# A change to a kernel

A Trainium2 kernel in Tile for eight cores. Each change is traced through the code before it is run; then its result is given, and at the end why.

## The inputs

From the reference program:

~~~python
kernel_name = 'mk_adj_preln_d1_adj_r2_a017d9'
_drawn_inputs = setup_float32
def setup_float32(seed: int=0):
    np.random.seed(seed)
    _w = jnp.asarray
    def _rec_inputs():
        import jax
        import jax.numpy as jnp
        _gk = jax.random.key(0)
        x = -0.0002928 + 1 * jax.random.normal(jax.random.fold_in(_gk, 1), (8192, 256), jnp.float32)
        _w = (1.0 + jnp.arange(8192, dtype=jnp.float32)) ** (-0.5)
        _w = _w / _w.mean()
        _pij = jnp.clip(0.000244141 * _w[:, None] * _w[None, :], 0.0, 1.0)
        _a = jax.random.uniform(jax.random.fold_in(_gk, 2), (8192, 8192)) < _pij
        _a = jnp.logical_or(_a, jnp.eye(8192, dtype=bool))
        _af = _a.astype(jnp.float32)
        _af = _af * jax.random.uniform(jax.random.fold_in(_gk, 3), (8192, 8192), jnp.float32, 0.05, 1)
        adj = _af
        return (x, adj)
    x, adj = _rec_inputs()
    def _L0_gnn_setup():
        import jax, jax.numpy as jnp
        import numpy as np
        EPS = 1e-08
        key = jax.random.key(0)
        k1, k2, k3, k4 = jax.random.split(key, 4)
        N, IN, OUT = (4096, 256, 256)
        x = jax.random.normal(k1, (N, IN), dtype=jnp.float32)
        adj = jax.random.uniform(k2, (N, N), dtype=jnp.float32)
        W = jax.random.normal(k3, (OUT, IN), dtype=jnp.float32) * (1.0 / np.sqrt(IN))
        b = jax.random.normal(k4, (OUT,), dtype=jnp.float32) * 0.01
        return {'x': x, 'adj': adj, 'W': W, 'b': b}
    _L0_gnn_all = _L0_gnn_setup()
    _L0_gnn_in = {k: v for k, v in _L0_gnn_all.items() if k in ('W', 'b')}
    del _L0_gnn_all
    return {'x': x, 'adj': adj, 'L0_gnn_W': _L0_gnn_in['W'], 'L0_gnn_b': _L0_gnn_in['b']}
def setup_float32(seed=0):
    import zlib
    import numpy as np
    out = dict(_drawn_inputs(seed))
    spreads = {}
    factors = {'L0_gnn_b': 7.393}
    for name, (base, spread) in spreads.items():
        noise = np.random.default_rng([zlib.crc32(name.encode()), seed]).standard_normal(out[name].shape)
        drawn = base * np.exp(spread * noise) if base else spread * noise
        out[name] = jnp.asarray(drawn.astype(out[name].dtype))
    for name, factor in factors.items():
        out[name] = (out[name] * factor).astype(out[name].dtype)
    return out
def setup_inputs():
    return {k: jnp.asarray(v).astype(jnp.bfloat16) for k, v in setup_float32(0).items()}
~~~

## The kernel

This version passes the check below.

~~~python
from concourse import mybir
import concourse.bass as bass
from concourse.masks import make_identity
from concourse.libnrt import ArmIdentity, PhysicalAddress
from concourse.replica_groups import get_dma_mask_from_physical
BF = mybir.dt.bfloat16
F32 = mybir.dt.float32
AF = mybir.ActivationFunctionType
ALU = mybir.AluOpType
ENG = mybir.EngineType
D = 256
NK = 8
NU = 16
GROUP = [list(range(8))]
ARMS = 128
PROMPT = (5, 6, 7, 8, 9)
NPE = 5
STEPS = [(u, None) for u in range(5)] + [(5, 0), (5, 1), (6, None), (7, 0), (7, 1), (8, 0), (9, 0), (8, 1), (9, 1),
                                         (10, None), (11, 0), (11, 1), (12, None), (13, 0), (13, 1), (14, None),
                                         (15, 0), (15, 1)]
FINAL = {u: s for s, (u, A) in enumerate(STEPS)}
PLACE = [(0, 0), (1, 0), (2, 0), (0, 0), (1, 0), (2, 0), (2, 1), (0, 0), (1, 0), (1, 1), (2, 0), (0, 0), (2, 1), (0, 1),
         (1, 0), (2, 0), (2, 1), (0, 0), (1, 0), (1, 1), (2, 0), (0, 0), (0, 1)]
DEFER = {4: 0, 6: 0}
SLOT = [0, 1, 2, 3, 4, 5, 6, 7, 8, 9, 10, 10, 11, 11, 11, 11]
PREP = {0: 0.9, 1: 0.6, 2: 0.3, 3: 0.6, 4: 0.3, 5: 0.6}
def input_shard_spec():
    rows = (("core_a", "core_b", "hbm"), None)
    return {"adj": rows, "x": rows}
def plan():
    load = [5.6, 9.2, 13.4, 17.3, 21.2, 23.5, 25.0, 28.9, 31.0, 32.7, 35.0, 36.9, 39.2, 41.5, 45.3, 47.5, 49.3, 53.0,
            54.9, 57.0, 60.8, 63.1, 64.7]
    t_z = [load[FINAL[u]] + (5.6 if u < NPE else 5.0 if u in PROMPT else 8.0) for u in range(NU)]
    t_z = [max(t_z[v] for v in range(NU) if SLOT[v] == SLOT[u]) for u in range(NU)]
    t_tr = {}
    for s, (u, A) in enumerate(STEPS):
        for half in range(2) if A is None else [A]:
            t_tr[u // 2, half] = load[s] + (2.8 if u < 2 else 1.7 if A == 0 else 2.3 if u < NPE else 3.5 if A is None else 3.5)
    events = [(load[FINAL[u]] + 0.95, 1.2, ("sum", u)) for u in range(NPE)]
    events += [(load[FINAL[u]] + 2.2, c, ("prep", u)) for u, c in PREP.items()]
    events.sort()
    todo = {m: list(range(NU)) for m in range(NK)}
    begun = set()
    items = [[] for _ in STEPS]
    t, s, c = 5.5, 0, 0.526
    while any(todo.values()):
        while s + 1 < len(STEPS) and load[s + 1] - 1.0 <= t and not any(e[2][1] <= STEPS[s][0] and FINAL[e[2][1]] <= s for e in events):
            s += 1
        if events and events[0][0] <= t + 0.5 * c:
            t0, cost, item = events.pop(0)
            items[s].append(item)
            t = max(t, t0) + cost
            continue
        best = None
        for m in range(NK):
            if not todo[m] or (m % 2 and m - 1 not in begun):
                continue
            u = todo[m][0]
            if t_tr[m, u // 8] > t or t_z[u] > t:
                continue
            left = len(todo[m]) if t < t_z[NU - 1] else 1000 - (m // 2 + 4 * (m % 2))
            if best is None or left > best[0]:
                best = (left, m, u)
        if best is None:
            if 0 < s <= FINAL[11]:
                items[s].append(None)
            t += 0.16
            continue
        _, m, u = best
        todo[m].pop(0)
        begun.add(m)
        items[s].append((m, u))
        t += c
    return items
def kernel(tc, ins, outs):
    nc = tc.nc
    adj, x, W, bvec = ins["adj"], ins["x"], ins["L0_gnn_W"], ins["L0_gnn_b"]
    out = outs[0]
    items = plan()
    pid = nc.sync.partition_id()
    phys = {ArmIdentity(k, n=ARMS).logical: k for k in range(ARMS)}
    with tc.sbuf_pool(name="res", bufs=1) as res, \
         tc.sbuf_pool(name="junkp", bufs=1) as junkp, \
         tc.sbuf_pool(name="work", bufs=2) as work, \
         tc.psum_pool(name="accp", bufs=1) as accp, \
         tc.psum_pool(name="psp", bufs=1) as psp, \
         tc.manual_schedule(engines={ENG.PE, ENG.DVE, ENG.Activation, ENG.SP, ENG.Pool}):
        prep_pool = tc.sbuf_pool(name="prep", bufs=1)
        prep = prep_pool.__enter__()
        adjT = [res.tile([128, 32, 128], F32, name=f"adjT{k}") for k in range(NK)]
        adjB = [t[:].bitcast(BF).rearrange("p b (i t) -> p b i t", t=2) for t in adjT]
        zr = [res.tile([128, 2, 2, D], BF, name=f"zr{u}") for u in range(NU)]
        natb = [res.tile([128, 2, 2048], BF, name=f"nat{i}") for i in range(3)]
        acc = [accp.tile([128, 2, D], F32, name=f"acc{m}") for m in range(4)]
        xh = [res.tile([128, 2, D], BF, name=f"x{h}") for h in range(4)]
        xs = [xh[k // 2][:, k % 2] for k in range(NK)]
        z0s = [res.tile([128, D], BF, name=f"z0_{k}") for k in range(NK)]
        dis = res.tile([128, NK], F32, name="dis")
        adj_q = adj[:, :].rearrange("i (a c) -> a i c", a=4)
        def load_step(s):
            (u, A), (j, half) = STEPS[s], PLACE[s]
            for I in range(2):
                rows = slice(64 * u + 32 * I, 64 * u + 32 * I + 32)
                if A is None:
                    for a in range(4):
                        nc.sync.dma_start(out=natb[j][32 * a:32 * a + 32, I], in_=adj[rows, 2048 * a:2048 * a + 2048])
                else:
                    for h in range(2):
                        c0, c1 = 1024 * h + 512 * A, 1024 * half + 512 * h
                        nc.sync.dma_start(out=natb[j][:, I, c1:c1 + 512], in_=adj_q[:, rows, c0:c0 + 512])
        x_v = x[:, :].rearrange("(h k p) d -> h p k d", p=128, k=2)
        w_nat = prep.tile([128, 2, D], BF, name="w_nat")
        b_bc = res.tile([128, D], BF, name="b_bc")
        nc.sync.dma_start(out=xh[0][:], in_=x_v[0])
        nc.scalar.dma_start(out=w_nat[:], in_=W[:, :].rearrange("(o p) d -> p o d", p=128))
        nc.scalar.dma_start(out=xh[1][:], in_=x_v[1])
        load_step(0)
        nc.sync.dma_start(out=xh[2][:], in_=x_v[2])
        load_step(1)
        nc.sync.dma_start(out=xh[3][:], in_=x_v[3])
        load_step(2)
        eps5 = res.tile([128, 1], F32, name="eps5")
        nc.vector.memset(eps5[:], 1e-5)
        eps8 = res.tile([128, 1], F32, name="eps8")
        nc.vector.memset(eps8[:], 1e-8)
        warm = res.tile([128, 1], F32, name="warm")
        nc.scalar.activation(warm[:], eps5[:], AF.Sqrt)
        ident = prep.tile([128, 128], BF, name="ident")
        make_identity(nc, ident[:])
        m32 = res.tile([128, 32], BF, name="m32")
        with nc.allow_low_precision(reason="zeros and ones"):
            nc.vector.tensor_reduce(m32[:], ident[:].rearrange("p (b i) -> p i b", b=4),
                                    axis=mybir.AxisListType.X, op=ALU.add)
        wT = prep.tile([128, 2, D], BF, name="wT")
        wps = psp.tile([128, 2, D], BF, name="tp")
        for ii in range(2):
            for o in range(2):
                nc.tensor.transpose(wps[:, ii, 128 * o:128 * o + 128], w_nat[:, o, 128 * ii:128 * ii + 128], ident[:])
        nc.scalar.copy(wT[:], wps[:])
        rstd = [res.tile([128, 2], F32, name=f"rstd{p}") for p in range(4)]
        mv = res.tile([128, 2, 2], F32, name="mv")
        st = res.tile([128, 2, 6], F32, name="st")
        nm = [res.tile([128, 2], F32, name=f"nm{p}") for p in range(4)]
        sv = [res.tile([128, 2], F32, name=f"sv{p}") for p in range(4)]
        ys, tps, yTs, zps = {}, {}, {}, {}
        def junk_act(n, rows=slice(0, 128)):
            return junkp.tile([128, 2048], mybir.dt.uint8, name="ja")[rows, 0:n]
        def prep_n(p, j):
            nc.scalar.activation(junk_act(D), xh[p][:, j], AF.Copy, scale=-1.0 / D, accum_out=nm[p][:, j:j + 1])
        def prep_v(p, j):
            nc.scalar.activation(junk_act(D), xh[p][:, j], AF.Square, bias=nm[p][:, j:j + 1],
                                 accum_out=sv[p][:, j:j + 1])
        def prep_q(p):
            nc.scalar.activation(rstd[p][:], sv[p][:], AF.Sqrt, bias=eps5[:], scale=1.0 / D)
        def prep_r(p):
            nc.vector.reciprocal(rstd[p][:], rstd[p][:])
        def prep_y(p, j):
            k = 2 * p + j
            ys[k] = prep.tile([128, D], BF, name="y", bufs=4)
            if p:
                nc.scalar.activation(ys[k][:], xs[k], AF.Relu, bias=nm[p][:, j:j + 1])
            else:
                nc.vector.tensor_scalar(ys[k][:], xs[k], mv[:, j, 0:1], 0.0, op0=ALU.subtract, op1=ALU.max)
        def prep_t(p):
            tp = tps[p] = psp.tile([128, 2, 2, 128], BF, name="tp")
            for j in range(2):
                for ii in range(2):
                    nc.tensor.transpose(tp[:, j, ii], ys[2 * p + j][:, 128 * ii:128 * ii + 128], ident[:])
        def prep_c(p):
            yTs[p] = prep.tile([128, 2, 2, 128], BF, name="yT")
            nc.scalar.copy(yTs[p][:], tps[p][:])
        def prep_m(p):
            zps[p] = psp.tile([128, 2, D], F32, name=f"zp{p % 2}")
            for j in range(2):
                for ii in range(2):
                    nc.tensor.matmul(zps[p][:, j], lhsT=yTs[p][:, j, ii], rhs=wT[:, ii], start=ii == 0, stop=ii == 1)
        def prep_z(k):
            nc.scalar.activation(z0s[k][:], zps[k // 2][:, k % 2], AF.Copy, scale=rstd[k // 2][:, k % 2:k % 2 + 1])
        for j in range(2):
            nc.vector.bn_stats(st[:, j], xs[j])
        for j in range(2):
            nc.vector.bn_aggr(mv[:, j], st[:, j])
        for j in range(2):
            prep_y(0, j)
        nc.scalar.activation(rstd[0][:], mv[:, :, 1], AF.Sqrt, bias=eps5[:], scale=1.0)
        prep_r(0)
        prep_t(0)
        prep_c(0)
        for j in range(2):
            prep_n(1, j)
            prep_v(1, j)
        for j in range(2):
            prep_y(1, j)
        dve_fill = {1: [(prep_r, 1)], 3: [(prep_r, 2)], 4: [(prep_r, 3)]}
        pe_fill = {0: [(prep_m, 0), (prep_t, 1)], 1: [(prep_m, 1)], 2: [(prep_t, 2)], 3: [(prep_m, 2)], 4: [(prep_t, 3)],
                   5: [(prep_m, 3)]}
        stats = {p: [(f, p, j) for f in (prep_n, prep_v) for j in range(2)] for p in range(2, 4)}
        relus = {p: [(prep_y, p, j) for j in range(2)] for p in range(2, 4)}
        act_fill = {0: [(prep_z, 1), (prep_q, 1), (prep_c, 1)], 1: stats[2] + relus[2] + [(prep_q, 2)],
                    2: [(prep_z, 2), (prep_z, 3), (prep_c, 2)] + stats[3],
                    3: relus[3] + [(prep_q, 3), (prep_z, 4), (prep_z, 5)], 4: [(prep_c, 3)], 9: [(prep_z, 6)],
                    11: [(prep_z, 7)]}
        parts = [res.tile([128, 2, 2], F32, name=f"parts{i}") for i in range(6)]
        for ps in parts:
            nc.gpsimd.memset(ps[:], 0.0)
        def run(table, u):
            for f, *args in table.get(u, []):
                f(*args)
        idle = acc[3][:, 0]
        started = [False] * NK
        def unit_product(m, u):
            bank = acc[m // 2]
            for b in range(2):
                for t in range(2):
                    st_ = (m % 2 == 0) and not started[m]
                    started[m] = True
                    nc.tensor.matmul(bank[:, m % 2], lhsT=adjB[m][:, 2 * u + b, :, t], rhs=zr[u][:, b, t],
                                     start=st_, stop=u == NU - 1 and b == 1 and t == 1, skip_group_check=True)
        gats = {}
        split = {u for u, A in STEPS if A is not None}
        def parts_of(u):
            return parts[u % 4] if u in split else parts[4 + u % 2]
        sqs = {}
        rs = psp.tile([128, D], F32, name="rs")
        deg5 = res.tile([128, 1], F32, name="deg5")
        def sum_rows(u):
            for c in range(0, 2048, D):
                for I in range(2):
                    r0 = 64 * (u % 2) + 32 * I
                    nc.tensor.matmul(rs[r0:r0 + 32], lhsT=m32[:], rhs=natb[PLACE[FINAL[u]][0]][:, I, c:c + D],
                                     start=c == 0, stop=c == 2048 - D, skip_group_check=True)
        def gather(u):
            ps = parts_of(u)
            gat = gats[u] = work.tile([32, 4, 4], F32, name="gat")
            eng = nc.vector if u in PROMPT else nc.gpsimd
            for q in range(4):
                eng.tensor_copy(gat[:, q], ps[32 * q:32 * q + 32].rearrange("p i j -> p (i j)"))
        def root(u):
            if u < NPE:
                rows = slice(64 * (u % 2), 64 * (u % 2) + 64)
                nc.scalar.activation(junk_act(D, rows), rs[rows], AF.Copy, accum_out=deg5[rows])
                sq = sqs[u] = work.tile([128, 1], F32, name="sq")
                nc.scalar.activation(sq[rows], deg5[rows], AF.Sqrt, bias=eps8[rows], scale=1.0)
            else:
                deg = work.tile([32, 2], F32, name="deg")
                nc.vector.tensor_reduce(deg[:], gats[u][:].rearrange("p q (i j) -> p i q j", i=2),
                                        axis=mybir.AxisListType.XY, op=ALU.add)
                sq = sqs[u] = work.tile([32, 2], F32, name="sq2")
                nc.scalar.activation(sq[:], deg[:], AF.Sqrt, bias=eps8[0:32], scale=1.0)
        def invert(u):
            k, b0 = u // 2, 64 * (u % 2)
            if u < NPE:
                nc.vector.reciprocal(dis[b0:b0 + 64, k:k + 1], sqs[u][b0:b0 + 64])
            else:
                for I in range(2):
                    nc.vector.reciprocal(dis[b0 + 32 * I:b0 + 32 * I + 32, k:k + 1], sqs[u][:, I:I + 1])
        with tc.collective(replica_groups=GROUP, shared_outs=[z[:] for z in zr], sems=SLOT[-1] + 2) as cc:
            sems = cc.sems
            def send(u):
                k, b0 = u // 2, 64 * (u % 2)
                z = z0s[k]
                nc.vector.tensor_scalar(z[b0:b0 + 64], z0s[k][b0:b0 + 64], dis[b0:b0 + 64, k:k + 1], None,
                                        op0=ALU.mult)
                for t in range(2):
                    n = cc.remote_dma_broadcast_einops(
                        zr[u][:, :, t], z[b0 + t:b0 + 64:2], remote_sem=sems[SLOT[u]], local_sem=sems[-1],
                        repeat="R (b q) f -> S (R q) b f", sizes=dict(q=16))
                if u == NU - 1 or SLOT[u] != SLOT[u + 1]:
                    mine = [v for v in range(NU) if SLOT[v] == SLOT[u]]
                    cc.wait_inc(sems[SLOT[u]], 2 * len(mine) * n, acquire=[zr[v][:] for v in mine])
            def freed_by(s):
                whole = STEPS[s][1] is None
                return max((FINAL[STEPS[r][0]] if STEPS[r][0] < NPE else r for r in range(s) if PLACE[r][0] == PLACE[s][0] and
                            (whole or STEPS[r][1] is None or PLACE[r] == PLACE[s])), default=-1)
            pending, loaded = None, 3
            for _ in range(10):
                nc.tensor.matmul(idle, lhsT=ident[:], rhs=xs[0], start=True, stop=True, skip_group_check=True)
            for s, (u, A) in enumerate(STEPS):
                k, h = u // 2, u % 2
                j, half = PLACE[s]
                nat, ps = natb[j], parts_of(u)
                def act_sum(I, i, c0, c1):
                    nc.scalar.activation(junk_act(c1 - c0), nat[:, I, c0:c1], AF.Copy, accum_out=ps[:, I, i:i + 1])
                def dve_sum(I, i, c0, c1):
                    jd = junkp.tile([128, 1024], BF, name="jd")
                    nc.vector.tensor_scalar(jd[:, 0:c1 - c0], nat[:, I, c0:c1], 1.0, None, op0=ALU.mult, op1=ALU.add,
                                            accum_out=ps[:, I, i:i + 1])
                def transpose(I):
                    n, c0, b0 = (32, 0, 0) if A is None else (16, 1024 * half, 16 * A)
                    src = nat[:, I, c0:c0 + 64 * n].bitcast(F32).rearrange("p (h b q) -> p b h q", h=2, q=16)
                    nc.vector.transpose(adjT[k][:, b0:b0 + n, 64 * h + 32 * I:64 * h + 32 * I + 32], src)
                final = s == FINAL[u]
                prompt = final and u in PROMPT
                c0 = 1024 * half
                if u < NPE:
                    for I in range(2):
                        transpose(I)
                        if not I:
                            run(dve_fill, u)
                elif A is None:
                    act_sum(0, 0, 0, 2048)
                    transpose(0)
                    if pending is not None:
                        root(pending)
                    act_sum(1, 0, 0, 1024)
                    dve_sum(1, 1, 1024, 2048)
                    if pending is not None:
                        invert(pending)
                        send(pending)
                    transpose(1)
                else:
                    act_sum(0, A, c0, c0 + 1024)
                    transpose(0)
                    if pending in DEFER:
                        invert(pending)
                        send(pending)
                    (dve_sum if A or u == 9 else act_sum)(1, A, c0, c0 + 1024)
                    if not prompt:
                        transpose(1)
                    if pending is not None and pending not in DEFER:
                        root(pending)
                        invert(pending)
                        send(pending)
                pending = None
                for item in items[s]:
                    if item is None:
                        nc.tensor.matmul(idle, lhsT=ident[:], rhs=wT[:, 0], start=True, stop=True, skip_group_check=True)
                    elif item[0] == "sum":
                        v = item[1]
                        sum_rows(v)
                        root(v)
                        if v == 0:
                            run(pe_fill, 0)
                            prep_z(0)
                        if v not in DEFER:
                            invert(v)
                            send(v)
                    elif item[0] == "prep":
                        if item[1]:
                            run(pe_fill, item[1])
                    elif s < len(STEPS) - 1:
                        unit_product(*item)
                if final:
                    run(act_fill, u)
                if u == 10 and final:
                    prep_pool.__exit__(None, None, None)
                    recv_pool = tc.sbuf_pool(name="recvp", bufs=1)
                    recvp = recv_pool.__enter__()
                    extra = [recvp.tile([128, 7, D], BF, name=f"extra{i}") for i in range(2)]
                if final and u >= NPE:
                    gather(u)
                if prompt:
                    root(u)
                    if A is not None:
                        transpose(1)
                    if u not in DEFER:
                        invert(u)
                        send(u)
                if final and (u in DEFER or u >= NPE and not prompt):
                    pending = u
                while loaded < len(STEPS) and freed_by(loaded) <= s:
                    load_step(loaded)
                    loaded += 1
                if s == len(STEPS) - 3:
                    nc.sync.dma_start(out=b_bc[:], in_=bvec[:].unsqueeze(0).to_broadcast([128, D]))
            root(NU - 1)
            invert(NU - 1)
            send(NU - 1)
            cc.wait_inc(sems[-1], 2 * NU * nc.gpsimd.remote_dma_broadcast_local_sem_inc, block_collective=True)
        for m in range(NK):
            nc.vector.tensor_tensor(out=xs[m], in0=xs[m], in1=b_bc[:], op=ALU.add)
        recv = [natb[m // 2][:, m % 2, 0:7 * D].rearrange("p (r f) -> p r f", r=7) for m in range(6)] \
            + [e[:] for e in extra]
        with tc.collective(replica_groups=GROUP, shared_outs=[n[:] for n in natb] + [e[:] for e in extra],
                           sems=NK + 1) as cc:
            sems = cc.sems
            done = [0] * NK
            for lst in items[:-1]:
                for item in lst:
                    if item and isinstance(item[0], int):
                        done[item[0]] += 1
            order = []
            for m, v in items[-1]:
                unit_product(m, v)
                done[m] += 1
                if done[m] == NU:
                    order.append(m)
                    nc.vector.scalar_tensor_tensor(out=xs[m], in0=acc[m // 2][:, m % 2], scalar=dis[:, m:m + 1],
                                                   in1=xs[m], op0=ALU.mult, op1=ALU.add)
            for arm in tc.SwitchCoreId([ENG.Pool], n=ARMS):
                rank = arm.logical % 8
                dst = phys[arm.logical - rank]
                pa_ = ArmIdentity(dst, n=ARMS).pa
                if rank:
                    for m in order:
                        mask = get_dma_mask_from_physical(int(arm), dst)
                        cc.remote_dma(recv[m][:, rank - 1], xs[m], remote_sem=sems[m], local_sem=sems[NK],
                                      pid=pa_.pnc, routing_id=pa_.rid, dma_engine_mask=mask)
                    cc.wait_inc(sems[NK], NK * bin(mask).count("1"), block_collective=True)
                else:
                    n = 0
                    for r in range(1, 8):
                        n += bin(get_dma_mask_from_physical(phys[arm.logical + r], int(arm))).count("1")
                    cc.wait_entry_barrier(synchronizes=[recv[order[0]]])
                    for m in order:
                        cc.wait_inc(sems[m], n, acquire=[recv[m]])
            out_v = out[:, :].rearrange("(r m p) d -> m p r d", r=8, m=NK)
            with tc.If(pid == 0):
                for m in order:
                    nc.sync.dma_start(out=out_v[m, :, 0], in_=xs[m])
                    nc.sync.dma_start(out=out_v[m, :, 1:8], in_=recv[m])
        recv_pool.__exit__(None, None, None)
~~~

## The check

Each version is built for the chip and then run in the instruction-level simulator with its race detector on. The run must end, and the outputs must be finite and agree with the reference within bounds. A version can fail by a data race, a semaphore race, a deadlock, NaN or inf, wrong values, a read of memory that it has not written, or a refusal by the build. The simulator fills memory that was never written with NaN and refuses most reads of bytes that still belong to an earlier tile. Tile gives a tile its slot at its first write; tiles of one tag take their slots in the order in which the code first writes them, while other ready work may be reordered; a deadlock over slots is found when the kernel is built.

## Change 1, to the kernel above

~~~diff
--- before.py
+++ after.py
@@ -14,7 +14,7 @@
 GROUP = [list(range(8))]
 ARMS = 128
 PROMPT = (5, 6, 7, 8, 9)
-NPE = 5
+NPE = 7
 STEPS = [(u, None) for u in range(5)] + [(5, 0), (5, 1), (6, None), (7, 0), (7, 1), (8, 0), (9, 0), (8, 1), (9, 1),
                                          (10, None), (11, 0), (11, 1), (12, None), (13, 0), (13, 1), (14, None),
                                          (15, 0), (15, 1)]
@@ -297,6 +297,9 @@
                         transpose(I)
                         if not I:
                             run(dve_fill, u)
+                            if pending is not None:
+                                invert(pending)
+                                send(pending)
                 elif A is None:
                     act_sum(0, 0, 0, 2048)
                     transpose(0)
~~~

### Trace

1. Hunk one sets `NPE` from 5 to 7. It feeds `plan()` (`t_z`, `t_tr`, the "sum" events), `load_step` timing through `freed_by`, `root`, `invert`, the `if u < NPE` branch, and `gather`. Units 5 and 6 move to `rs`, `deg5`, `sq` and `m32`. Hunk two adds `invert(pending)` and `send(pending)` after `transpose(0)` in that branch; it touches `dis`, `z0s`, `zr` and `sems`.

2. Hunk two, by hand. At s=4 unit 4 is final and in `DEFER`, so `pending = 4`. At s=5, `(5, 0)`, the branch is now `u < NPE`: `transpose(0)`, `run(dve_fill, 5)` (empty), then `invert(4)`, `send(4)`. `root(4)` ran in unit 4's sum item, so `sqs[4]` exists. Unit 4 is still sent once. At s=6 and s=7 `pending` is None. The hunk does what the moved branch needs.

3. Does `sum_rows(5)` see the whole row? Steps 5 and 6 load places (2,0) and (2,1), both in `natb[2]`, columns 0-1023 and 1024-2047. `sum_rows` reads `natb[2][:, I, 0:2048]` in eight pieces, and `m32` folds the four quarters. Output rows are 64 and 96 of `rs`. Unit 6 reads `natb[0]` into rows 0 and 32. All bytes are loaded before use.

4. Can a reload overtake the sum? `freed_by(10)` takes `FINAL[5]` = 6 from r=5, and the load follows the items of s=6. In `plan()`, `s` cannot leave 6 while ("sum", 5) is queued, since 5 <= 5 and 6 <= 6. Event times 25.95 (sum 5), 27.2 (prep 5) and 29.85 (sum 6) keep the order. Unit 6 is held at s=7 likewise. The loads close on `not any(e[2][1] <= STEPS[s][0] and FINAL[e[2][1]] <= s for e in events)`.

5. Transposes of unit 5 in the new branch: A=0 gives n=16, b0=0, c0=0; A=1 gives b0=16, c0=1024. These are the same expressions as the split branch used, and `gather(5)`, `gather(6)` are skipped by `u >= NPE`, so the unwritten row sums in `parts` are not needed.

6. Who else handles units 5 and 6? `PROMPT = (5, 6, 7, 8, 9)` is unchanged, and `prompt = final and u in PROMPT` does not test `NPE`. At s=6, u=5, A=1, `prompt` is true. The items of s=6 contain ("sum", 5): `sum_rows(5)`, `root(5)`, and since 5 is not in `DEFER`, `invert(5)`, `send(5)`. After the items, `if prompt:` runs `root(5)`, `transpose(1)`, and `if u not in DEFER:` again `invert(5)`, `send(5)`. Unit 5 is sent twice.

7. Consequences of the second send. `z = z0s[2]`, and `nc.vector.tensor_scalar(z[64:128], z0s[2][64:128], dis[64:128, 2:3], ...)` works in place, so the second call gives z0 * dis * dis. It writes bytes that the two broadcasts of the first send read. Their reads are signalled by `local_sem=sems[-1]`, whose only printed wait is at the end of the collective; nothing printed makes the vector write wait for it. The acquire in the first `cc.wait_inc` names `zr[5]`, not z.

8. The receiving side: both sends write the same slices of `zr[5]` on every core. The Trainium skill's DMA page states that two DMAs through the same engine are not ordered, and that only a wait on the completion semaphore orders them. The second broadcast is issued after local vector work, without a printed wait on the first one's arrival at all peers. Two writes of the same bytes are unordered.

9. Semaphores: `sems[5]` receives twice the increments of one send. The first wait for 2*n can be met by a fast core's second send in place of a slow core's first. `sems[-1]` gets 2*17 increments' worth against a wait for `2 * NU`, so that count can be reached with some sends unfinished. Whether the builder adds an order through z is left out of the printed lines.

10. Unit 6: `prompt` at s=7 repeats `root(6)` only; 6 is in `DEFER`, so there is one `invert`/`send` at s=8 through `if pending in DEFER`. `rs` rows 0-63 still hold unit 6. Harmless.

11. Weighing: the double `send(5)` is certain on every schedule. The overwrite of `z0s[2][64:128]` under the first broadcast's read comes earliest, followed by the doubled writes of `zr[5]`. The ambiguous semaphore counts are the next candidate, and the squared scaling would give wrong values if neither were caught. The forecast is failure by a data race.

Verdict before the run: it fails with a data race (chance of passing: 3 in 100).

### Result

The version failed with a data race.

~~~text
concourse.bass_interp.WorkerRaceCondition: Worker process crashed during simulation: 1 (exit code 1), 2 (exit code 1), 3 (exit code 1), 4 (exit code 1), 5 (exit code 1), 6 (exit code 1), 7 (exit code 1), 8 (exit code 1)
Worker 1 raised bass_rust.RaceCondition: Single-core race (core 0)
WRITE(z0_2_153) without proper synchronization with prior op READ(z0_2_153) that updates collective_12_88 to 176, but this WRITE only waited on collective_12_88 >= 0. The prior op reads the source of core 0's remote-DMA group 11: 1 of 8 directions arrived; core 0 semaphore 106: arrival value 2, this WRITE is ordered after 0 (semaphore values counted in increments since the start of the program).
Prior Instruction I-621 :  PL RemoteDMABroadcastHostgenTriggerAnt wait:S[DVE_88]>=39 out=[dt.bfloat16@zr5_129_set:[[1024, 128], [512, 2], [1, 256]]] in=[dt.bfloat16@z0_2_153_set+16384:[[512, 32], [1, 256]]] contiguous_bytes=512 remote_sem=106 remote_sem_name=collective_5_88 local_sem_update=SyncUpdate(sync_type='semaphore', id=113, ant_name='collective_12_88', update_mode='sem-add-imm', update_value=16, update_reg=None) src_stride_d=0 src_stride_i=8388608 src_stride_j=524288 dst_stride_s=4194304 dst_stride_i=1024 dst_stride_j=262144 dim_i=2 dim_j=16 dst_shared=False cce=0 cce_dtype=0 replica_g [cut]
Current Instruction I-639 : DVE TensorScalarPtr wait:S[DVE_88]>=41 out=[dt.bfloat16@z0_2_153_set+16384:[[256, 64], [1, 256]]] in=[dt.bfloat16@z0_2_153_set+16384:[[256, 64], [1, 256]], dt.float32@dis_159_set+514:[[8, 64], [1, 1]]] op0=AluOpType.mult reverse0=False op1=AluOpType.bypass reverse1=False apply_transpose=False is_tensor_scalar_addr=False is_scalar_tensor_tensor=False is_tensor_tensor_scan=False negate_second_output=False  update:S[DVE_88]++1 layer=timed_kernel
Prior Instruction Traceback:
File "kernel.py", line 340, in kernel
send(v)
File "kernel.py", line 265, in send
n = cc.remote_dma_broadcast_einops(
~~~

## Trying a fix

Steps 6 and 7 found it: prior I-621 reads `z0_2_153` as group 11, taking `collective_12_88` to 176 (16 * 11, the first broadcast of `send(5)`), and current I-639 is the second scaling, ordered after 0. `PROMPT` must drop units 5 and 6, whose root the items already supply.

~~~diff
--- before.py
+++ after.py
@@ -14,5 +14,5 @@
 GROUP = [list(range(8))]
 ARMS = 128
-PROMPT = (5, 6, 7, 8, 9)
+PROMPT = (7, 8, 9)
 NPE = 7
 STEPS = [(u, None) for u in range(5)] + [(5, 0), (5, 1), (6, None), (7, 0), (7, 1), (8, 0), (9, 0), (8, 1), (9, 1),
~~~

Unit 5 is now sent only by its sum item, and unit 6 only at s=8 through `pending`, giving 16 sends for `2 * NU`. The repeated `root` calls and the extra `transpose(1)` vanish too. `plan()` is unchanged by the edit, as `u < NPE` is tested first. The remaining risk is that schedule: filler matmuls reading `wT` after `prep_pool` closes at s=14. By hand, products stay continuous from 32.7 past s=16, so none should appear. Chance of passing: 88 in 100.

The patched version passed the check.

The run confirms that dropping 5 and 6 from `PROMPT` clears the message, and that no other fault that the check can see is left in the patched version; the patched version was not run on a chip. It cures the fault: unit 5 is scaled and sent once, and both hunks of the change stay. "must drop units 5 and 6" is too strong: unit 6 had one send, and only `root(6)` ran twice. `if prompt:` was another place to mend, with a test of `u >= NPE`.

## Why change 1 failed

The rule, from code and message together: a rewrite of a send's source must be ordered after the send's read of it, which here the `local_sem` count shows. Before the change, unit 5 had no sum item, so the prompt block sent it once. A chip would be harmed: the second send carries z0 · dis · dis whatever the timing, and the Trainium skill's DMA page takes the full completion count as the sign that the data has landed.

The trace in hindsight. The forecast was right, and step 6 decided it by finding `send(5)` in both the sum item and the prompt block; step 7 followed it to the write under the first broadcast's read. Recounted: sum 5 at 25.0 + 0.95 = 25.95, sum 6 at 28.9 + 0.95 = 29.85, and 2 × 17 = 34 broadcasts against a wait for 32. Step 9 left open whether the builder orders the write through z; the message settles that it does not. Step 9 also does not mention that the second call declares a second 2 × n on `sems[5]`. The doubled `zr[5]` writes (step 8) and the counts (step 9) were not run as faults of their own; the patched version sends unit 5 once and has neither.

To carry over. When a constant moves a unit from one processing path to another, list every condition that still admits that unit and count how often each in-place scale and send runs for it.
